# A change to a kernel

A Trainium2 kernel in raw Bass. Each change is traced through the code before it is run; then its result is given, and at the end why.

## The inputs

The reference program's inputs, by name, type and shape:

~~~text
dense_ctx: float32 [1024, 16]
ids: int32 [1024, 32]
tbl_0: float32 [1250, 64]
tbl_1: float32 [1000, 64]
tbl_2: float32 [125000, 64]
tbl_3: float32 [12500, 64]
tbl_4: float32 [12500, 64]
tbl_5: float32 [125000, 64]
tbl_6: float32 [1250, 64]
tbl_7: float32 [12500, 64]
tbl_8: float32 [125000, 64]
tbl_9: float32 [12500, 64]
tbl_10: float32 [1250, 64]
tbl_11: float32 [1000, 64]
tbl_12: float32 [1000, 64]
tbl_13: float32 [12500, 64]
tbl_14: float32 [1000, 64]
tbl_15: float32 [1000, 64]
tbl_16: float32 [1250, 64]
tbl_17: float32 [12500, 64]
tbl_18: float32 [1000, 64]
tbl_19: float32 [12500, 64]
tbl_20: float32 [1250, 64]
tbl_21: float32 [1000, 64]
tbl_22: float32 [12500, 64]
tbl_23: float32 [1250, 64]
tbl_24: float32 [1000, 64]
tbl_25: float32 [1000, 64]
tbl_26: float32 [1250, 64]
tbl_27: float32 [1250, 64]
tbl_28: float32 [1250, 64]
tbl_29: float32 [1000, 64]
tbl_30: float32 [1000, 64]
tbl_31: float32 [1000, 64]
W_top1: float32 [208, 512]
b_top1: float32 [512]
W_top2: float32 [512, 256]
b_top2: float32 [256]
W_top3: float32 [256, 1]
L0_rec_W1: float32 [128, 1024]
L0_rec_b1: float32 [128]
L0_rec_W2: float32 [128, 2048]
L0_rec_b2: float32 [128]
~~~

## The kernel

This version passes the check below. Parts that the changes do not touch are left out, as marked.

~~~python
import numpy as np
import concourse.bass as bass
from concourse import mybir
from contextlib import ExitStack
B, F0, D = 1024, 32, 64
O = 128
HID = 64
DENSE, TOP1, TOP2 = 16, 512, 256
ROWS = [1250, 1000, 125000, 12500, 12500, 125000, 1250, 12500, 125000, 12500, 1250, 1000, 1000, 12500, 1000, 1000,
        1250, 12500, 1000, 12500, 1250, 1000, 12500, 1250, 1000, 1000, 1250, 1250, 1250, 1000, 1000, 1000]
P = 128
N = 1024
HALF = 512
EX = N // D
CH = B // EX
JG = EX // 2
GROUPS = CH // 2
REPS = P // F0
LOOPS = CH // 2 - 1
PAIRS1, PAIRS2 = 2, 8
APART = F0 // 2
KEPT = F0 + APART
# ... lines 23 to 45 stand in the diff
    ctx = ExitStack()
    with ctx:
        def sb(name, shape, dt=F32):
            return ctx.enter_context(nc.sbuf_tensor(name, shape, dt))
        def sem(name):
            return ctx.enter_context(nc.semaphore(name))
        scratch = nc.dram_tensor("field_rows", [CH, KEPT, N], F32, kind="Internal").ap()
        gates = nc.dram_tensor("gates", [CH, 8, 16], I32, kind="Internal").ap()
        ids_sb = sb("ids_sb", [P, B // REPS + JG], I32)
        row_no = sb("row_no", [P, 2, JG // 2], I32)
        gathered = sb("gathered", [P, JG * D])
        fields = sb("fields", [P, N])
        rot = sb("rot", [P, 2, 4, N])
        x1 = sb("x1", [P, N])
        x1_arr = sb("x1_arr", [P, 2, 4, N])
        z = sb("z", [P, 6, 2, N])
# ... lines 62 to 70 stand in the diff
        w5_minus_sb = sb("w5_minus_sb", [P, 1])
        w5_parts = sb("w5_parts", [P, O], F32R)
# ... lines 73 to 79 stand in the diff
        feat_b = sb("feat_b", [P, B])
        wt3_sb = sb("wt3_sb", [P, 2])
        bt1_sb = sb("bt1_sb", [P, 4])
        bt2_sb = sb("bt2_sb", [P, 2])
        h1 = z[:, 0:2, :, :].rearrange("p a b n -> p (a b) n")
        h2 = z[:, 4, :, :]
        staged = z[:, 0, :, :].rearrange("p a n -> p (a n)")
        w2_all = staged[:, 0:2 * PAIRS2 * O].rearrange("p (t o) -> p t o", o=O)
        staged = z[:, 1, 0, :]
        w1b_sb = staged[:, 0:4 * O].rearrange("p (t o) -> p t o", o=O)
        w5_sb = z[:, 1, 1, 0:O]
        w5_high = z2_high[:, 0, 0, 0:O]
        y_sb = z[0:1, 5, 0, :]
# ... lines 93 to 101 stand in the diff
        w2h_ready, w2m_ready, w2_ready = sem("w2h_ready"), sem("w2m_ready"), sem("w2_ready")
        feat_zero, ids_summed = sem("feat_zero"), sem("ids_summed")
        row_ready = sem("row_ready")
        rows_here = sem("rows_here")
        stored0, stored = sem("stored0"), sem("stored")
        fields_here, apart_here = sem("fields_here"), sem("apart_here")
        rot_here = [[sem(f"rot_here{s}_{j}") for j in range(2)] for s in range(2)]
# ... lines 109 to 118 stand in the diff
        sum1_done, sum2_done = sem("sum1_done"), sem("sum2_done")
        kept1, kept2 = sem("kept1"), sem("kept2")
        top_mm, h1_ready, h2_ready, y_ready, y_stored = (sem("top_mm"), sem("h1_ready"), sem("h2_ready"),
                                                         sem("y_ready"), sem("y_stored"))
        block = ctx.enter_context(nc.Block())
        def window(i, k, first, count=F0, step=N):
            return bass.AP(tensor=scratch.tensor, offset=(2 * i + k) * (KEPT * N) + first * N,
                           ap=[[N, count], [step, REPS], [1, N]])
        def store(queue, g, qp, again, done):
            rows, first = (2 * APART, F0) if again else (2 * F0, 0)
            dst = bass.AP(tensor=scratch.tensor, offset=g * (2 * KEPT * N) + qp * (KEPT * N) + first * N,
                          ap=[[JG * D, rows], [1, JG * D]])
            queue.dma_start(dst, gathered[64 * qp:64 * qp + rows, :]).then_inc(done, 16)
        def repeated(u, first, count):
            at = 64 * u + first
            return x1[at:at + count, :].unsqueeze(1).to_broadcast([count, REPS, N])
        @block.sync
        def _(sp):
            sp.dma_start(ids_sb[:], ids).then_inc(ids_here, 16)
            sp.dma_start(base_sb[:], base).then_inc(ids_here, 16)
            sp.dma_start(w1_sb[:], w1a).then_inc(w1_here, 16)
            sp.dma_start(w1b_sb, w1b).then_inc(w1_here, 16)
            sp.dma_start(w5_sb, w1c).then_inc(w1_here, 16)
            sp.dma_start(w5_minus_sb[:], w5_minus).then_inc(w1_here, 16)
            sp.dma_start(b1_sb[:], b1).then_inc(w1_here, 16)
            sp.dma_start(b2_sb[:], b2).then_inc(w1_here, 16)
            sp.dma_start(w2_all, w2).then_inc(w2_here, 16)
            sp.wait_ge(feat_zero, 1)
            sp.dma_start(feat_b[0:DENSE, :], dense).then_inc(dense_here, 16)
            for dst, src in ((wt3_sb, wt3), (bt1_sb, bt1), (bt2_sb, bt2)):
                sp.dma_start(dst[:], src).then_inc(dense_here, 16)
            def load_fields(i, k, dst=fields[:]):
                sp.dma_start(dst, window(i, k, 0, step=0)).then_inc(fields_here, 16)
            def load_apart(i, k):
                sp.dma_start(apart, window(i, k, 0, count=APART, step=0)).then_inc(apart_here, 16)
            def load_rot(i, k, t):
                sp.dma_start(rot[:, k % 2, t, :], window(i, k, 4 * t)).then_inc(rot_here[k % 2][t // 2], 16)
            def spread_x1(i, k, order):
                s = k % 2
                if order == 0:
                    if exists(i, k, 2):
                        sp.wait_ge(z2_ready, PAIRS2 * (2 * i + k - 1))
                    sp.wait_ge(x1_ready, 2 * i + k + 1)
                    for u in range(2):
                        sp.dma_start(x1_arr[:, s, u, :], repeated(u, 0, 32)).then_inc(x1_arr_here[s][0], 16)
                else:
                    for r in range(2):
                        for u in range(2):
                            sp.dma_start(x1_arr[64 * r:64 * r + 64, s, 2 + u, :],
                                         repeated(u, 16 * (1 - r), 16)).then_inc(x1_arr_here[s][1], 16)
            sp.wait_ge(rows_here, 16 * JG)
            for qp in range(2):
                for again in range(2):
                    store(sp, 0, qp, again, stored0)
            sp.wait_ge(stored0, 16 * STORES)
            load_fields(0, 0)
            load_apart(0, 0)
            for t in range(4):
                load_rot(0, 0, t)
            sp.wait_ge(fields_here, 16)
            load_fields(0, 1, dst=x1_arr[:, 1, 0, :])
            for t in range(4):
                load_rot(0, 1, t)
# ... lines 182 to 198 stand in the diff
            phase(0, 1)
            with sp.Fori(1, LOOPS) as i:
                phase(i, 0)
                phase(i, 1)
            for order in range(2):
                spread_x1(LOOPS, 1, order)
            sp.wait_ge(z2_ready, PAIRS2 * (CH - 1))
            for dst, src in ((wt1a_sb, wt1a), (wt1b_sb, wt1b), (wt2_sb, wt2)):
                sp.dma_start(dst, src).then_inc(top_here, 16)
            sp.wait_ge(y_ready, 2)
            sp.dma_start(y, y_sb).then_inc(y_stored, 16)
            sp.wait_ge(y_stored, 16)
        @block.gpsimd
        def _(pool):
            pool.memset(feat_b[:], 0.0).then_inc(feat_zero, 1)
            pool.wait_ge(ids_here, 32)
            pool.tensor_tensor(ids_sb[:], ids_sb[:], base_sb, op=ALU.add).then_inc(ids_summed, 1)
            pool.wait_ge(ids_summed, 1)
# ... lines 217 to 224 stand in the diff
                                            ).then_inc(rows_here, 16)
            def store_group(g):
                pool.wait_ge(rows_here, 16 * JG * (g + 1))
                for qp in range(2):
                    for again in range(2):
                        store(pool, g, qp, again, stored)
            def gate(i, n):
                dst = bass.AP(tensor=gates.tensor, offset=i * (8 * 16) + n * 16, ap=[[16, 1], [1, 16]])
                pool.dma_start(dst, ids_sb[0:1, 0:16]).then_inc(gate_passed, 16)
            def add_leftover(i, k):
                pool.wait_ge(z5_minus_ready, 2 * i + k + 1)
# ... lines 236 to 246 stand in the diff
            gathers(0)
            gathers(1)
            pool.wait_ge(rows_here, 16 * JG)
            row_numbers(1, 0)
            row_numbers(1, 1)
            pool.wait_ge(row_ready, 4)
            pool.wait_ge(stored0, 16 * STORES)
            gathers(0)
            gathers(1)
# ... lines 256 to 279 stand in the diff
            dve.tensor_tensor(w1_sb[:], w1_sb[:], w1b_sb, op=ALU.add).then_inc(w1_ready, 1)
            dve.tensor_copy(w5_high, w5_sb).then_inc(w5h_ready, 1)
            dve.wait_ge(w5h_ready, 1)
            dve.scalar_tensor_tensor(w5_parts[:], w5_high.bitcast(F32), w5_minus_sb[:], w5_sb, op0=ALU.mult,
                                     op1=ALU.add).then_inc(w5_ready, 1)
            dve.wait_ge(w2_here, 16)
            for n, p in enumerate(FULL):
# ... lines 287 to 302 stand in the diff
            def products16(i, k):
                src = source(i, k)
                dve.wait_ge(fields_here, 16 * (2 * i + k + 1))
# ... lines 306 to 311 stand in the diff
                dve.wait_ge(fields_here, 16 * (2 * i + k + 1))
# ... lines 313 to 383 stand in the diff
            with dve.Fori(1, LOOPS) as i:
# ... lines 385 to 404 stand in the diff
                act.wait_ge(mm1_done, 3 * (2 * i + k + 1))
# ... lines 406 to 412 stand in the diff
                    half, at = divmod(e * D, HALF)
                    last = act.activation(ps[rows, half, at:at + D], ps[rows, half, at:at + D], ACT.Relu,
                                          bias=bias[rows, :],
                                          accum_out=sums[rows, e:e + 1])
                return last
            def sum1_begin(i, k):
# ... lines 419 to 427 stand in the diff
                    act.activation(feat_b[rows, bass.ds((2 * i + k) * EX, EX)], sums1[rows, :],
                                   ACT.Copy).then_inc(kept1, 1)
            def sum2(i, k):
                act.wait_ge(mm2_done, PAIRS2 * (2 * i + k + 1))
                rows = slice(0, P)
# ... lines 433 to 463 stand in the diff
            sum1_begin(0, 0)
            sum1_end(0, 0)
            phase(0, 0)
            phase(0, 1)
            with act.Fori(1, LOOPS) as i:
# ... lines 469 to 478 stand in the diff
                    sum2(LOOPS, 1)
                for m in range(4):
                    act.wait_ge(top_mm, TOP_STEPS * half + m + 1)
                    act.activation(h1[:, m, cols], top_banks[m], ACT.Relu,
                                   bias=bt1_sb[:, m:m + 1]).then_inc(h1_ready, 1)
                for m in range(2):
                    act.wait_ge(top_mm, TOP_STEPS * half + 4 + m + 1)
                    act.activation(h2[:, m, cols], top_banks[m], ACT.Relu,
                                   bias=bt2_sb[:, m:m + 1]).then_inc(h2_ready, 1)
                act.wait_ge(top_mm, TOP_STEPS * (half + 1))
                act.activation(y_sb[:, cols], top_banks[2][0:1, :], ACT.Copy).then_inc(y_ready, 1)
# ... lines 490 to 510 stand in the diff
                    for m, (w, tile) in enumerate(products):
                        for half in range(2):
                            last = pe.matmul(ps2[k % 2][:, half, :], w[:, a, :], tile[:, a, half * HALF:(half + 1) * HALF],
# ... lines 514 to 582 stand in the diff
                cols = slice(half * HALF, (half + 1) * HALF)
                pe.wait_ge(kept1, 2 * CH)
                pe.wait_ge(kept2, CH - 1 if half == 0 else CH)
                for m in range(4):
                    if half:
                        pe.wait_ge(y_ready, 1)
                    pe.matmul(top_banks[m], wt1a_sb[:, m * P:(m + 1) * P], feat_a[:, cols], start=True, stop=False)
                    pe.matmul(top_banks[m], wt1b_sb[:, m * P:(m + 1) * P], feat_b[:, cols], start=False,
                              stop=True).then_inc(top_mm, 1)
                pe.wait_ge(h1_ready, 4 * (half + 1))
                for m in range(2):
                    for kt in range(4):
                        last = pe.matmul(top_banks[m], wt2_sb[:, kt, m * P:(m + 1) * P], h1[:, kt, cols],
                                         start=(kt == 0), stop=(kt == 3))
                    last.then_inc(top_mm, 1)
                pe.wait_ge(h2_ready, 2 * (half + 1))
                for kt in range(2):
                    last = pe.matmul(top_banks[2][0:1, :], wt3_sb[:, kt:kt + 1], h2[:, kt, cols],
                                     start=(kt == 0), stop=(kt == 1))
                last.then_inc(top_mm, 1)
def layouts(inputs):
    a = {k: np.asarray(v) for k, v in inputs.items()}
    out = {}
    out["table"] = np.concatenate([a[f"tbl_{f}"] for f in range(F0)])
    out["ids"] = np.ascontiguousarray(a["ids"].reshape(2, 2, B // 4, F0).transpose(0, 3, 1, 2).reshape(P, B // 4))
    out["ids"] = np.concatenate([out["ids"], np.zeros((P, JG), out["ids"].dtype)], axis=1)
    first = np.concatenate([[0], np.cumsum(ROWS)[:-1]]).astype(np.int32)
    base = np.broadcast_to(first[None, :, None, None], (2, F0, 2, B // 4 + JG))
    out["base"] = np.ascontiguousarray(base.reshape(P, -1))
    out["dense"] = np.ascontiguousarray(
        a["dense_ctx"].reshape(2, 2, GROUPS, JG, DENSE).transpose(4, 2, 0, 1, 3).reshape(DENSE, B))
    rows1 = np.r_[0:32, 64:96, 32:64, 96:128]
    w1 = a["L0_rec_W1"][rows1].reshape(O, F0, F0)
    t, i, k = np.ix_(np.arange(4), np.arange(F0), np.arange(REPS))
    one, other = i + 0 * t + 0 * k, (i + 4 * t + k) % F0
    tile = lambda x: np.ascontiguousarray(x.transpose(2, 3, 1, 0).reshape(P, -1, O))
    there, back = w1[:, one, other], w1[:, other, one].copy()
    back[:, 0, :, 0] = 0
    out["w1a"], out["w1b"] = tile(there), tile(back)
    i = np.arange(APART)
    orders = np.stack([w1[:, i, i + APART]] * 2 + [w1[:, i + APART, i]] * 2, axis=-1)
    out["w1c"] = np.ascontiguousarray(np.concatenate([orders.transpose(1, 2, 0).reshape(64, O)] * 2))
    out["w5_minus"] = np.tile(np.array([0, -1], np.float32), P // 2).reshape(P, 1)
    w2 = a["L0_rec_W2"].reshape(O, HID, F0)
    p, u, i, k = np.ix_(np.arange(PAIRS2), np.arange(2), np.arange(F0), np.arange(REPS))
    row = 32 * u + (i + APART * np.array(ARR)[p]) % F0 + 0 * k
    field = (i + 4 * np.array(TILE)[p] + k + 0 * u) % F0
    out["w2"] = np.ascontiguousarray(w2[:, row, field].transpose(3, 4, 1, 2, 0).reshape(P, 2 * PAIRS2, O))
    out["b1"], out["b2"] = a["L0_rec_b1"][rows1].reshape(P, 1), a["L0_rec_b2"].reshape(P, 1)
    wt1 = a["W_top1"]
    out["wt1a"] = np.ascontiguousarray(wt1[HID:HID + O])
    gap = np.zeros((32, TOP1), np.float32)
    out["wt1b"] = np.concatenate([wt1[HID + O:], gap[DENSE:], wt1[0:32], gap, wt1[32:HID]])
    out["bt1"] = np.ascontiguousarray(a["b_top1"].reshape(4, P).T)
    out["wt2"] = np.ascontiguousarray(a["W_top2"].reshape(4, P, TOP2).transpose(1, 0, 2))
    out["bt2"] = np.ascontiguousarray(a["b_top2"].reshape(2, P).T)
    out["wt3"] = np.ascontiguousarray(a["W_top3"].reshape(2, P).T)
    return out
def kernel(**inputs):
    import concourse.bacc as bacc
    from concourse.bass_utils import run_bass_kernel_spmd
    nc = bacc.Bacc("TRN2", target_bir_lowering=False, num_devices=1)
    arrays = layouts(inputs)
    args = {name: nc.dram_tensor(f"in_{name}", x.shape, mybir.dt.from_np(x.dtype), kind="ExternalInput").ap()
            for name, x in arrays.items()}
    out = nc.dram_tensor("out_y", (1, B), mybir.dt.float32, kind="ExternalOutput").ap()
# ... lines 649 to 651 left out
    return np.ascontiguousarray(got.reshape(GROUPS, 2, 2, JG).transpose(1, 2, 0, 3).reshape(B, 1))
~~~

## The check

Each version is built for the chip and then run in the instruction-level simulator with its race detector on. The run must end, and the outputs must be finite and agree with the reference within bounds. A version can fail by a data race, a semaphore race, a deadlock, NaN or inf, wrong values, a read of memory that it has not written, or a refusal by the build. The simulator fills memory that was never written with NaN and refuses most reads of bytes that still belong to an earlier tile.

## Change 1, to the kernel above

~~~diff
--- before.py
+++ after.py
@@ -23,23 +23,24 @@
 STORES = 4
 TILE = (0, 1, 0, 1, 2, 2, 3, 3)
 ARR = (0, 0, 1, 1, 0, 1, 0, 1)
-SUMMED = (0,)
-SPLIT = (3, 5, 7)
-PE_ORDER = (1, 2, 3, 4, 5, 0, 6, 7)
-PARTED = SUMMED + SPLIT
+SUMMED = 0
+SPLIT = (1, 4, 7)
+POOLED = (3, 5)
+HALVED = (1, 3, 4, 5, 7)
+PARTED = (SUMMED,) + HALVED
 FULL = tuple(p for p in range(PAIRS2) if p not in PARTED)
-NS, ND = len(SPLIT), len(SUMMED)
-SLOTS = 2
+NS, NP, NH = len(SPLIT), len(POOLED), len(HALVED)
+PE_ORDER = (2, 1, 3, 4, 0, 6, 5, 7)
 TOP_STEPS = 7
-X1_BEFORE = (0, 2)
 SLOT1 = (2, 3)
 SLOT2 = (0, 1, 4, 5, 2, 3, 5, 4)
-TILE_READ = [max(p for p in range(PAIRS2) if TILE[p] == t) + 1 for t in range(4)]
+HIGH_SLOT = {1: 0, 3: 1, 4: 2, 5: 0, 7: 1}
+HIGH_LAST = {1: (5, 1), 3: (7, 1), 4: (4, 1), 5: (1, 0), 7: (3, 0)}
+LOW_SLOT = {1: 0, 3: 1, 4: 0, 5: 1, 7: 0}
+LOW_LAST = {1: (7, 1), 3: (5, 1), 4: (1, 0), 5: (3, 0), 7: (4, 0)}
 PE_DONE = [PE_ORDER.index(p) + 1 for p in range(PAIRS2)]
 def exists(i, k, back):
     return not isinstance(i, int) or 2 * i + k >= back
-def part_slot(k, n):
-    return (NS * k + n) % SLOTS
 def build(nc, table, ids, base, dense, w1a, w1b, w1c, w5_minus, w2, b1, b2, wt1a, wt1b, bt1, wt2, bt2, wt3, y):
     F32, F32R, I32 = mybir.dt.float32, mybir.dt.float32r, mybir.dt.int32
     ALU, ACT = mybir.AluOpType, mybir.ActivationFunctionType
@@ -62,9 +63,9 @@
         leftover = sb("leftover", [P, N])
         z5, apart = leftover[0:64, :], leftover[64:128, :]
         z5_parts = sb("z5_parts", [P, N], F32R)
-        z2_high = sb("z2_high", [P, SLOTS, 2, N], F32R)
-        z2_low = sb("z2_low", [P, SLOTS, 2, N], F32R)
-        zs = sb("zs", [P, ND, 2, N], F32R)
+        z2_high = sb("z2_high", [P, 3, 2, N], F32R)
+        z2_low = sb("z2_low", [P, 2, 2, N], F32R)
+        zs = sb("zs", [P, 2, N], F32R)
         sums1 = sb("sums1", [P, EX])
         sums2 = sb("sums2", [P, EX])
         w1_sb = sb("w1_sb", [P, 4, O])
@@ -73,7 +74,7 @@
         w2_sb = sb("w2_sb", [P, 2 * len(FULL), O])
         w2_high = sb("w2_high", [P, 2 * len(PARTED), O], F32R)
         w2_low = sb("w2_low", [P, 2 * len(PARTED), O], F32R)
-        w2_minus = sb("w2_minus", [P, 2 * ND, O], F32R)
+        w2_minus = sb("w2_minus", [P, 2, O], F32R)
         b1_sb = sb("b1_sb", [P, 1])
         b2_sb = sb("b2_sb", [P, 1])
         feat_a = sb("feat_a", [P, B])
@@ -93,9 +94,10 @@
         base_sb = z[:, 4, 0, 0:B // REPS + JG].bitcast(I32)
         wt1a_sb, wt1b_sb = rot[:, 0, 0, 0:TOP1], rot[:, 0, 0, TOP1:2 * TOP1]
         wt2_sb = rot[:, 0, 1, :].rearrange("p (t o) -> p t o", o=TOP2)
-        ps1 = [ctx.enter_context(nc.psum_tensor(f"ps1_{s}", [P, 2, HALF], F32)) for s in range(2)]
+        ps1 = ctx.enter_context(nc.psum_tensor("ps1", [P, 2, HALF], F32))
+        rot_ps = ctx.enter_context(nc.psum_tensor("rot_ps", [P, 2, HALF], F32))
         ps2 = [ctx.enter_context(nc.psum_tensor(f"ps2_{s}", [P, 2, HALF], F32)) for s in range(2)]
-        top_banks = [ps1[0][:, 0, :], ps1[0][:, 1, :], ps1[1][:, 0, :], ps1[1][:, 1, :]]
+        top_banks = [ps1[:, 0, :], ps1[:, 1, :], rot_ps[:, 0, :], rot_ps[:, 1, :]]
         ids_here = sem("ids_here")
         w1_here, w2_here, dense_here, top_here = sem("w1_here"), sem("w2_here"), sem("dense_here"), sem("top_here")
         w1_ready, w5h_ready, w5_ready = sem("w1_ready"), sem("w5h_ready"), sem("w5_ready")
@@ -109,10 +111,10 @@
         z1_ready, z5_ready, z5h_ready = sem("z1_ready"), sem("z5_ready"), sem("z5h_ready")
         z5_minus_ready, z5_low_here = sem("z5_minus_ready"), sem("z5_low_here")
         z2_ready, high_ready = sem("z2_ready"), sem("high_ready")
-        low_ready = sem("low_ready")
+        low_ready, pool_low_ready, copy_ready = sem("low_ready"), sem("pool_low_ready"), sem("copy_ready")
         gate_passed = sem("gate_passed")
         minus_ready, minus_used = sem("minus_ready"), sem("minus_used")
-        summed_here = [sem(f"summed_here{d}") for d in range(ND)]
+        summed_here = sem("summed_here")
         mm1_done, mm2_done = sem("mm1_done"), sem("mm2_done")
         x1_ready = sem("x1_ready")
         x1_arr_here = [[sem(f"x1_arr_here{s}_{cp}") for cp in range(2)] for s in range(2)]
@@ -182,17 +184,23 @@
             sp.wait_ge(z5_ready, 1)
             load_apart(0, 1)
             def phase(i, k):
+                done = PAIRS2 * (2 * i + k)
                 if k == 0:
                     sp.wait_ge(stored, 16 * STORES * (i + 1))
+                sp.wait_ge(z5_ready, 2 * i + k + 2)
+                load_apart(i, k + 2)
+                sp.wait_ge(copy_ready, 2 * (2 * i + k) + 1)
+                sp.wait_ge(z2_ready, done + 3)
+                load_rot(i, k + 2, 2)
+                load_rot(i, k + 2, 0)
                 sp.wait_ge(z1_ready, PAIRS1 * (2 * i + k + 2))
-                sp.wait_ge(z5_ready, 2 * i + k + 2)
                 load_fields(i, k + 2)
-                load_apart(i, k + 2)
-                for t in range(4):
-                    if t in X1_BEFORE:
-                        spread_x1(i, k + 1, X1_BEFORE.index(t))
-                    sp.wait_ge(z2_ready, PAIRS2 * (2 * i + k) + TILE_READ[t])
-                    load_rot(i, k + 2, t)
+                sp.wait_ge(z2_ready, done + 4)
+                load_rot(i, k + 2, 1)
+                for order in range(2):
+                    spread_x1(i, k + 1, order)
+                sp.wait_ge(copy_ready, 2 * (2 * i + k) + 2)
+                load_rot(i, k + 2, 3)
             for order in range(2):
                 spread_x1(0, 0, order)
             phase(0, 0)
@@ -217,8 +225,8 @@
             def row_numbers(g, part):
                 cols = bass.ds(g * JG + part * (JG // 2), JG // 2)
                 pool.tensor_copy(row_no[:, part, :], ids_sb[:, cols]).then_inc(row_ready, 1)
-            def gathers(part):
-                for n in range(JG // 2):
+            def gathers(part, begin=0, end=JG // 2):
+                for n in range(begin, end):
                     j = part * (JG // 2) + n
                     pool.indirect_dma_start(gathered[:, j * D:(j + 1) * D], None, table,
                                             bass.IndirectOffsetOnAxis(ap=row_no[:, part, n:n + 1], axis=0)
@@ -236,11 +244,16 @@
                 gate(i, 3 * (k % 2))
                 pool.dma_start(z5_parts[64:128, :].bitcast(F32), z5, accum_op=ALU.add).then_inc(z5_low_here, 16)
             def add_products(i, k):
-                for d, p in enumerate(SUMMED):
-                    pool.wait_ge(minus_used, ND * (2 * i + k) + d + 1)
-                    gate(i, 3 * (k % 2) + d + 1)
-                    pool.dma_start(zs[:, d, :, :].bitcast(F32), z[:, SLOT2[p], :, :],
-                                   accum_op=ALU.add).then_inc(summed_here[d], 16)
+                pool.wait_ge(minus_used, 2 * i + k + 1)
+                gate(i, 3 * (k % 2) + 1)
+                pool.dma_start(zs[:].bitcast(F32), z[:, SLOT2[SUMMED], :, :], accum_op=ALU.add).then_inc(summed_here, 16)
+            def low(i, k, p):
+                last, back = LOW_LAST[p]
+                if exists(i, k, back):
+                    pool.wait_ge(mm2_done, PAIRS2 * (2 * i + k - back) + PE_DONE[last])
+                pool.wait_ge(high_ready, NH * (2 * i + k) + HALVED.index(p) + 1)
+                pool.tensor_tensor(z2_low[:, LOW_SLOT[p], :, :], z[:, SLOT2[p], :, :],
+                                   z2_high[:, HIGH_SLOT[p], :, :].bitcast(F32), op=ALU.subtract).then_inc(pool_low_ready, 1)
             row_numbers(0, 0)
             row_numbers(0, 1)
             pool.wait_ge(row_ready, 2)
@@ -256,24 +269,37 @@
             add_leftover(0, 0)
             store_group(1)
             row_numbers(2, 0)
-            with pool.Fori(0, GROUPS - 2) as i:
+            def group(i):
                 add_leftover(i, 1)
-                add_products(i, 0)
                 pool.wait_ge(stored, 16 * STORES * (i + 1))
                 pool.wait_ge(row_ready, 2 * i + 5)
                 row_numbers(i + 2, 1)
-                gathers(0)
+                gathers(0, 0, 1)
+                add_products(i, 0)
+                gathers(0, 1, 3)
+                low(i, 0, 3)
+                gathers(0, 3, 4)
+                low(i, 0, 5)
+                add_leftover(i, 2)
                 pool.wait_ge(rows_here, 16 * (JG * (i + 2) + JG // 2))
                 pool.wait_ge(row_ready, 2 * i + 6)
-                add_leftover(i, 2)
+                row_numbers(i + 3, 0)
+                gathers(1, 0, 1)
                 add_products(i, 1)
-                row_numbers(i + 3, 0)
-                gathers(1)
+                gathers(1, 1, 3)
+                low(i, 1, 3)
+                gathers(1, 3, 4)
+                low(i, 1, 5)
                 store_group(i + 2)
+            group(0)
+            with pool.Fori(1, GROUPS - 2) as i:
+                group(i)
             for c in range(CH - 4, CH):
                 if c + 1 < CH:
                     add_leftover(c // 2, c % 2 + 1)
                 add_products(c // 2, c % 2)
+                for p in POOLED:
+                    low(c // 2, c % 2, p)
         @block.vector
         def _(dve):
             dve.wait_ge(w1_here, 96)
@@ -287,16 +313,15 @@
                 dve.tensor_copy(w2_sb[:, 2 * n:2 * n + 2, :], w2_all[:, 2 * p:2 * p + 2, :]).then_inc(w2_ready, 1)
             for n, p in enumerate(PARTED):
                 dve.tensor_copy(w2_high[:, 2 * n:2 * n + 2, :], w2_all[:, 2 * p:2 * p + 2, :]).then_inc(w2h_ready, 1)
-            for d, p in enumerate(SUMMED):
-                dve.tensor_scalar(w2_minus[:, 2 * d:2 * d + 2, :], w2_all[:, 2 * p:2 * p + 2, :], -1.0, None,
-                                  op0=ALU.mult).then_inc(w2m_ready, 1)
+            dve.tensor_scalar(w2_minus[:], w2_all[:, 2 * SUMMED:2 * SUMMED + 2, :], -1.0, None,
+                              op0=ALU.mult).then_inc(w2m_ready, 1)
             for n, p in enumerate(PARTED):
                 dve.wait_ge(w2h_ready, n + 1)
                 whole, high = w2_all[:, 2 * p:2 * p + 2, :], w2_high[:, 2 * n:2 * n + 2, :].bitcast(F32)
-                dve.tensor_tensor(w2_low[:, 2 * n:2 * n + 2, :], *((high, whole) if p in SUMMED else (whole, high)),
+                dve.tensor_tensor(w2_low[:, 2 * n:2 * n + 2, :], *((high, whole) if p == SUMMED else (whole, high)),
                                   op=ALU.subtract).then_inc(w2_ready, 1)
             dve.wait_ge(w2_ready, PAIRS2)
-            dve.wait_ge(w2m_ready, ND)
+            dve.wait_ge(w2m_ready, 1)
             dve.wait_ge(w5_ready, 1)
             def source(i, k):
                 return x1_arr[:, 1, 0, :] if isinstance(i, int) and 2 * i + k == 1 else fields[:]
@@ -306,6 +331,7 @@
                 dve.wait_ge(apart_here, 16 * (2 * i + k + 1))
                 if exists(i, k, 1):
                     dve.wait_ge(z5_low_here, 16 * (2 * i + k))
+                    dve.wait_ge(z5h_ready, 2 * i + k)
                 dve.tensor_tensor(z5, src[64:128, :], apart, op=ALU.mult).then_inc(z5_ready, 1)
             def products1(i, k, j):
                 src = source(i, k)
@@ -313,71 +339,75 @@
                 dve.wait_ge(rot_here[k % 2][j], 32 * (i + k // 2 + 1))
                 if exists(i, k, 2):
                     if j == 0:
-                        dve.wait_ge(mm2_done, PAIRS2 * (2 * i + k - 2) + PE_DONE[4])
+                        dve.wait_ge(low_ready, NS * (2 * i + k - 2) + SPLIT.index(4) + 1)
                     else:
-                        dve.wait_ge(low_ready, NS * (2 * i + k - 2) + SPLIT.index(5) + 1)
+                        dve.wait_ge(pool_low_ready, NP * (2 * i + k - 2) + POOLED.index(5) + 1)
                 elif exists(i, k, 1):
-                    dve.wait_ge(mm1_done, j + 1)
+                    dve.wait_ge(mm1_done, 2 * j + 1)
                 dve.tensor_tensor(z[:, SLOT1[j], :, :], src.unsqueeze(1).to_broadcast([P, 2, N]),
                                   rot[:, k % 2, 2 * j:2 * j + 2, :], op=ALU.mult).then_inc(z1_ready, 1)
-            def low(i, k, n):
-                dve.wait_ge(high_ready, NS * (2 * i + k) + n + 1)
-                slot = part_slot(k, n)
-                dve.tensor_tensor(z2_low[:, slot, :, :], z[:, SLOT2[SPLIT[n]], :, :],
-                                  z2_high[:, slot, :, :].bitcast(F32), op=ALU.subtract).then_inc(low_ready, 1)
+            def low(i, k, p):
+                dve.wait_ge(high_ready, NH * (2 * i + k) + HALVED.index(p) + 1)
+                last, back = LOW_LAST[p]
+                if exists(i, k, back):
+                    dve.wait_ge(mm2_done, PAIRS2 * (2 * i + k - back) + PE_DONE[last])
+                dve.tensor_tensor(z2_low[:, LOW_SLOT[p], :, :], z[:, SLOT2[p], :, :],
+                                  z2_high[:, HIGH_SLOT[p], :, :].bitcast(F32), op=ALU.subtract).then_inc(low_ready, 1)
             def tile_free(i, k, p, last):
                 done = PAIRS2 * (2 * i + k)
-                if p in SUMMED:
+                if p == 0:
                     if exists(i, k, 1):
-                        dve.wait_ge(summed_here[SUMMED.index(p)], 16 * (2 * i + k))
-                elif p == 1:
+                        dve.wait_ge(summed_here, 16 * (2 * i + k))
+                elif p in (1, 2):
                     if exists(i, k, 1):
-                        dve.wait_ge(mm2_done, done - PAIRS2 + PE_DONE[1])
-                elif p == 2:
-                    if exists(i, k, 1):
-                        dve.wait_ge(low_ready, NS * (2 * i + k - 1) + SPLIT.index(7) + 1)
+                        dve.wait_ge(low_ready, NS * (2 * i + k - 1) + SPLIT.index((1, 7)[p - 1]) + 1)
                 elif p == 3:
                     if exists(i, k, 1):
                         dve.wait_ge(mm2_done, done - PAIRS2 + PE_DONE[6])
                 elif p == 4:
                     if last:
-                        dve.wait_ge(mm2_done, done - PAIRS2 + PE_DONE[4])
+                        dve.wait_ge(low_ready, NS * (2 * i + k - 1) + SPLIT.index(4) + 1)
                     else:
                         dve.wait_ge(mm1_done, 3 * (2 * i + k + 1) + 1)
                 elif p == 5:
                     if last:
-                        dve.wait_ge(low_ready, NS * (2 * i + k - 1) + SPLIT.index(5) + 1)
+                        dve.wait_ge(pool_low_ready, NP * (2 * i + k - 1) + POOLED.index(5) + 1)
                     else:
-                        dve.wait_ge(mm1_done, 3 * (2 * i + k + 1) + 2)
+                        dve.wait_ge(mm1_done, 3 * (2 * i + k + 2))
                 elif p == 6:
-                    dve.wait_ge(low_ready, NS * (2 * i + k) + SPLIT.index(3) + 1)
+                    dve.wait_ge(pool_low_ready, NP * (2 * i + k) + POOLED.index(3) + 1)
                 else:
                     dve.wait_ge(mm2_done, done + PE_DONE[2])
             def products2(i, k, p, last=False):
                 if p in (ARR.index(0), ARR.index(1)):
                     dve.wait_ge(x1_arr_here[k][ARR[p]], (32, 64)[ARR[p]] * (i + 1))
                 tile_free(i, k, p, last)
+                factor = rot[:, k, TILE[p], :]
+                if TILE[p] >= 2:
+                    dve.wait_ge(copy_ready, 2 * (2 * i + k) + TILE[p] - 1)
+                    factor = rot_ps[:].rearrange("p a n -> p (a n)")
                 dve.tensor_tensor(z[:, SLOT2[p], :, :], x1_arr[:, k, 2 * ARR[p]:2 * ARR[p] + 2, :],
-                                  rot[:, k, TILE[p]:TILE[p] + 1, :].to_broadcast([P, 2, N]),
-                                  op=ALU.mult).then_inc(z2_ready, 1)
-            def phase(i, k):
-                products1(i, k + 1, 0)
-                products2(i, k, 0)
-                if exists(i, k, 1):
-                    low(i, k - 1, 2)
-                products16(i, k + 1)
-                products2(i, k, 1)
-                products1(i, k + 1, 1)
-                products2(i, k, 2)
-                products2(i, k, 3)
-                products2(i, k, 4)
-                low(i, k, 0)
-                products2(i, k, 5)
-                products2(i, k, 6)
+                                  factor.unsqueeze(1).to_broadcast([P, 2, N]), op=ALU.mult).then_inc(z2_ready, 1)
+            def phase(i, k, last=False):
+                if not last:
+                    products1(i, k + 1, 0)
+                    products16(i, k + 1)
+                products2(i, k, 0, last)
+                if exists(i, k, 1):
+                    low(i, k - 1, 7)
+                products2(i, k, 1, last)
+                products2(i, k, 2, last)
+                if not last:
+                    products1(i, k + 1, 1)
+                products2(i, k, 3, last)
                 low(i, k, 1)
-                products2(i, k, 7)
+                products2(i, k, 4, last)
+                products2(i, k, 5, last)
+                low(i, k, 4)
+                products2(i, k, 6, last)
+                products2(i, k, 7, last)
+            products1(0, 0, 0)
             products16(0, 0)
-            products1(0, 0, 0)
             products1(0, 0, 1)
             phase(0, 0)
             phase(0, 1)
@@ -385,20 +415,15 @@
                 phase(i, 0)
                 phase(i, 1)
             phase(LOOPS, 0)
-            products2(LOOPS, 1, 0, last=True)
-            low(LOOPS, 0, 2)
-            for p in range(1, PAIRS2):
-                products2(LOOPS, 1, p, last=True)
-                if p - 1 in SPLIT:
-                    low(LOOPS, 1, SPLIT.index(p - 1))
-            low(LOOPS, 1, 2)
+            phase(LOOPS, 1, last=True)
+            low(LOOPS, 1, 7)
         @block.scalar
         def _(act):
             act.wait_ge(w1_here, 96)
             def high16(i, k):
                 act.wait_ge(z5_ready, 2 * i + k + 1)
                 if exists(i, k, 1):
-                    act.wait_ge(mm1_done, 3 * (2 * i + k))
+                    act.wait_ge(mm1_done, 3 * (2 * i + k - 1) + 2)
                 act.activation(z5_parts[64:128, :], z5, ACT.Copy, scale=-1.0).then_inc(z5_minus_ready, 1)
                 act.activation(z5_parts[0:64, :], z5, ACT.Copy).then_inc(z5h_ready, 1)
             def relu1(i, k):
@@ -406,7 +431,7 @@
                 if exists(i, k, 1):
                     for cp in range(2):
                         act.wait_ge(x1_arr_here[(k + 1) % 2][cp], (32, 64)[cp] * (i + (k + 1) // 2))
-                act.activation(x1[:], ps1[k % 2][:].rearrange("p a n -> p (a n)"), ACT.Relu,
+                act.activation(x1[:], ps1[:].rearrange("p a n -> p (a n)"), ACT.Relu,
                                bias=b1_sb[:]).then_inc(x1_ready, 1)
             def relu_sums(ps, bias, sums, rows, begin=0, end=EX):
                 for e in range(begin, end):
@@ -419,9 +444,9 @@
                 act.wait_ge(x1_ready, 2 * i + k + 1)
                 if exists(i, k, 1):
                     act.wait_ge(kept1, 2 * (2 * i + k))
-                relu_sums(ps1[k % 2], b1_sb, sums1, slice(0, P), 0, EX // 2)
+                relu_sums(ps1, b1_sb, sums1, slice(0, P), 0, EX // 2)
             def sum1_end(i, k):
-                relu_sums(ps1[k % 2], b1_sb, sums1, slice(0, P), EX // 2, EX).then_inc(sum1_done, 1)
+                relu_sums(ps1, b1_sb, sums1, slice(0, P), EX // 2, EX).then_inc(sum1_done, 1)
                 act.wait_ge(sum1_done, 2 * i + k + 1)
                 for first in (32, 96):
                     rows = slice(first, first + 32)
@@ -433,31 +458,40 @@
                 relu_sums(ps2[k % 2], b2_sb, sums2, rows).then_inc(sum2_done, 1)
                 act.wait_ge(sum2_done, 2 * i + k + 1)
                 act.activation(feat_a[:, bass.ds((2 * i + k) * EX, EX)], sums2[:], ACT.Copy).then_inc(kept2, 1)
-            def high(i, k, n):
-                p = SPLIT[n]
+            def high(i, k, p):
                 act.wait_ge(z2_ready, PAIRS2 * (2 * i + k) + p + 1)
-                if n >= SLOTS:
-                    act.wait_ge(mm2_done, PAIRS2 * (2 * i + k) + PE_DONE[SPLIT[n - SLOTS]])
-                elif exists(i, k, 1):
-                    act.wait_ge(mm2_done, PAIRS2 * (2 * i + k - 1) + PE_DONE[SPLIT[NS - SLOTS + n]])
-                act.activation(z2_high[:, part_slot(k, n), :, :], z[:, SLOT2[p], :, :], ACT.Copy).then_inc(high_ready, 1)
-            def minus(i, k, d):
-                p = SUMMED[d]
-                act.wait_ge(z2_ready, PAIRS2 * (2 * i + k) + p + 1)
-                if exists(i, k, 1):
-                    act.wait_ge(mm2_done, PAIRS2 * (2 * i + k - 1) + PE_DONE[p])
-                act.activation(zs[:, d, :, :], z[:, SLOT2[p], :, :], ACT.Copy, scale=-1.0).then_inc(minus_ready, 1)
-            def phase(i, k):
-                minus(i, k, 0)
-                high16(i, k + 1)
+                last, back = HIGH_LAST[p]
+                if exists(i, k, back):
+                    act.wait_ge(mm2_done, PAIRS2 * (2 * i + k - back) + PE_DONE[last])
+                act.activation(z2_high[:, HIGH_SLOT[p], :, :], z[:, SLOT2[p], :, :], ACT.Copy).then_inc(high_ready, 1)
+            def minus(i, k):
+                act.wait_ge(z2_ready, PAIRS2 * (2 * i + k) + SUMMED + 1)
+                if exists(i, k, 1):
+                    act.wait_ge(mm2_done, PAIRS2 * (2 * i + k - 1) + PE_DONE[SUMMED])
+                act.activation(zs[:], z[:, SLOT2[SUMMED], :, :], ACT.Copy, scale=-1.0).then_inc(minus_ready, 1)
+            def copy_rot(i, k, t):
+                act.wait_ge(rot_here[k][1], 32 * (i + 1))
+                if t == 3 or exists(i, k, 1):
+                    act.wait_ge(z2_ready, PAIRS2 * (2 * i + k) + (0, 6)[t - 2])
+                act.activation(rot_ps[:].rearrange("p a n -> p (a n)"), rot[:, k, t, :], ACT.Copy).then_inc(copy_ready, 1)
+            def phase(i, k, last=False):
+                if not last:
+                    high16(i, k + 1)
+                copy_rot(i, k, 2)
+                minus(i, k)
+                high(i, k, 1)
                 if exists(i, k, 1):
                     sum2(i, k - 1)
-                high(i, k, 0)
-                relu1(i, k + 1)
-                sum1_begin(i, k + 1)
-                high(i, k, 1)
-                sum1_end(i, k + 1)
-                high(i, k, 2)
+                high(i, k, 3)
+                if not last:
+                    relu1(i, k + 1)
+                high(i, k, 4)
+                high(i, k, 5)
+                copy_rot(i, k, 3)
+                if not last:
+                    sum1_begin(i, k + 1)
+                    sum1_end(i, k + 1)
+                high(i, k, 7)
             high16(0, 0)
             relu1(0, 0)
             act.wait_ge(dense_here, 64)
@@ -469,10 +503,7 @@
                 phase(i, 0)
                 phase(i, 1)
             phase(LOOPS, 0)
-            minus(LOOPS, 1, 0)
-            sum2(LOOPS, 0)
-            for n in range(NS):
-                high(LOOPS, 1, n)
+            phase(LOOPS, 1, last=True)
             for half in range(2):
                 cols = slice(half * HALF, (half + 1) * HALF)
                 if half == 0:
@@ -490,21 +521,21 @@
         @block.tensor
         def _(pe):
             def pair1(i, k, j):
-                if j == 0 and exists(i, k, 2):
-                    pe.wait_ge(sum1_done, 2 * i + k - 1)
+                if j == 0 and exists(i, k, 1):
+                    pe.wait_ge(sum1_done, 2 * i + k)
                 pe.wait_ge(z1_ready, PAIRS1 * (2 * i + k) + j + 1)
                 for a in range(2):
                     for half in range(2):
-                        last = pe.matmul(ps1[k % 2][:, half, :], w1_sb[:, 2 * j + a, :],
+                        last = pe.matmul(ps1[:, half, :], w1_sb[:, 2 * j + a, :],
                                          z[:, SLOT1[j], a, half * HALF:(half + 1) * HALF],
-                                         start=(j == 0 and a == 0), stop=False)
+                                         start=(j == 0 and a == 0), stop=(j == 1 and a == 1))
                 last.then_inc(mm1_done, 1)
             def apart16(i, k):
                 pe.wait_ge(z5h_ready, 2 * i + k + 1)
                 pe.wait_ge(z5_low_here, 16 * (2 * i + k + 1))
                 for half in range(2):
-                    last = pe.matmul(ps1[k % 2][:, half, :], w5_parts[:], z5_parts[:, half * HALF:(half + 1) * HALF],
-                                     start=False, stop=True)
+                    last = pe.matmul(ps1[:, half, :], w5_parts[:], z5_parts[:, half * HALF:(half + 1) * HALF],
+                                     start=False, stop=False)
                 last.then_inc(mm1_done, 1)
             def parts(i, k, products, begin=False, end=False):
                 for a in range(2):
@@ -514,69 +545,65 @@
                                              start=(begin and a == 0 and m == 0),
                                              stop=(end and a == 1 and m == len(products) - 1))
                 return last
-            def pair2_minus(i, k, d):
-                if d == 0 and exists(i, k, 2):
+            def pair2_minus(i, k):
+                if exists(i, k, 2):
                     pe.wait_ge(sum2_done, 2 * i + k - 1)
-                pe.wait_ge(minus_ready, ND * (2 * i + k) + d + 1)
-                w = slice(2 * d, 2 * d + 2)
-                parts(i, k, [(w2_minus[:, w, :], zs[:, d, :, :]), (w2_low[:, w, :], zs[:, d, :, :])],
-                      begin=(d == 0)).then_inc(minus_used, 1)
+                pe.wait_ge(minus_ready, 2 * i + k + 1)
+                parts(i, k, [(w2_minus, zs), (w2_low[:, 0:2, :], zs)], begin=True).then_inc(minus_used, 1)
             def pair2(i, k, p):
-                if p in SUMMED:
-                    d = SUMMED.index(p)
-                    pe.wait_ge(summed_here[d], 16 * (2 * i + k + 1))
-                    last = parts(i, k, [(w2_high[:, 2 * d:2 * d + 2, :], zs[:, d, :, :])], end=(p == PE_ORDER[-1]))
-                elif p in SPLIT:
-                    n = SPLIT.index(p)
-                    w, slot = slice(2 * (ND + n), 2 * (ND + n) + 2), part_slot(k, n)
-                    z_high, z_low = z2_high[:, slot, :, :], z2_low[:, slot, :, :]
-                    pe.wait_ge(low_ready, NS * (2 * i + k) + n + 1)
+                end = p == PE_ORDER[-1]
+                if p == SUMMED:
+                    pe.wait_ge(summed_here, 16 * (2 * i + k + 1))
+                    last = parts(i, k, [(w2_high[:, 0:2, :], zs)], end=end)
+                elif p in HALVED:
+                    n = PARTED.index(p)
+                    w = slice(2 * n, 2 * n + 2)
+                    z_high, z_low = z2_high[:, HIGH_SLOT[p], :, :], z2_low[:, LOW_SLOT[p], :, :]
+                    if p in POOLED:
+                        pe.wait_ge(pool_low_ready, NP * (2 * i + k) + POOLED.index(p) + 1)
+                    else:
+                        pe.wait_ge(low_ready, NS * (2 * i + k) + SPLIT.index(p) + 1)
                     last = parts(i, k, [(w2_high[:, w, :], z_high), (w2_low[:, w, :], z_high), (w2_high[:, w, :], z_low)],
-                                 end=(p == PE_ORDER[-1]))
+                                 end=end)
                 else:
                     pe.wait_ge(z2_ready, PAIRS2 * (2 * i + k) + p + 1)
                     n = FULL.index(p)
-                    last = parts(i, k, [(w2_sb[:, 2 * n:2 * n + 2, :], z[:, SLOT2[p], :, :])], end=(p == PE_ORDER[-1]))
+                    last = parts(i, k, [(w2_sb[:, 2 * n:2 * n + 2, :], z[:, SLOT2[p], :, :])], end=end)
                 last.then_inc(mm2_done, 1)
             def keep_awake(n):
                 for _ in range(n):
                     pe.matmul(ps2[1][:, 0, :], w2_sb[:, 0, :], w2_sb[:, 0:4, :], start=True, stop=True)
-            def phase(i, k):
-                pair1(i, k + 1, 0)
+            def phase(i, k, last=False):
+                if not last:
+                    pair1(i, k + 1, 0)
                 if exists(i, k, 1):
                     pair2(i, k - 1, PE_ORDER[-1])
-                pair2_minus(i, k, 0)
+                pair2_minus(i, k)
+                if not last:
+                    apart16(i, k + 1)
                 pair2(i, k, PE_ORDER[0])
-                pair1(i, k + 1, 1)
-                apart16(i, k + 1)
+                if not last:
+                    pair1(i, k + 1, 1)
                 for p in PE_ORDER[1:-1]:
                     pair2(i, k, p)
             pe.wait_ge(w1_ready, 1)
             pe.wait_ge(w5_ready, 1)
             pe.wait_ge(w2_ready, PAIRS2)
-            pe.wait_ge(w2m_ready, ND)
+            pe.wait_ge(w2m_ready, 1)
             pe.wait_ge(stored0, 16 * STORES)
             keep_awake(8)
             pair1(0, 0, 0)
+            apart16(0, 0)
             pair1(0, 0, 1)
-            apart16(0, 0)
-            pair1(0, 1, 0)
             keep_awake(2)
-            pair2_minus(0, 0, 0)
-            pair2(0, 0, PE_ORDER[0])
-            pair1(0, 1, 1)
-            apart16(0, 1)
-            for p in PE_ORDER[1:-1]:
-                pair2(0, 0, p)
+            phase(0, 0)
             phase(0, 1)
             with pe.Fori(1, LOOPS) as i:
                 phase(i, 0)
                 phase(i, 1)
             phase(LOOPS, 0)
-            pair2(LOOPS, 0, PE_ORDER[-1])
-            pair2_minus(LOOPS, 1, 0)
-            for p in PE_ORDER:
-                pair2(LOOPS, 1, p)
+            phase(LOOPS, 1, last=True)
+            pair2(LOOPS, 1, PE_ORDER[-1])
             pe.wait_ge(top_here, 48)
             pe.wait_ge(dense_here, 64)
             for half in range(2):
~~~

### Trace

1. Hunks in order.
- Constants: SUMMED 0, SPLIT (1,4,7) on the vector queue, POOLED (3,5) on gpsimd, FULL (2,6), PE_ORDER (2,1,3,4,0,6,5,7), and the slot and last-reader maps.
- Buffers: z2_high has 3 slots, z2_low 2, and zs loses a dimension.
- PSUM: one ps1 and a new rot_ps; top_banks moves onto both.
- Semaphores: pool_low_ready and copy_ready are new, summed_here is single.
- sync: the phase is reordered.
- gpsimd: gathers are split, `low` is added, group(0) is peeled.
- vector: new waits, tiles 2 and 3 are read from rot_ps, phase order changes.
- scalar: copy_rot is added, `high` is map driven.
- tensor: ps1 is single, apart16 sits between the pair1 calls, the tail becomes a phase.

2. Space. The total is near the limit, so bytes per partition are added. ids_sb 1056, row_no 32, gathered 2048, fields 4096, rot 32768, x1 4096, x1_arr 32768, z 49152: 126016. leftover and z5_parts 8192, z2_high 24576, z2_low 16384, zs 8192: 183360. sums 128, w1_sb 2048, w5 516, w2_sb 2048, w2_high and w2_low 12288, w2_minus 1024, biases 8, feats 8192, small tables 32: 209644. "SBUF — State Buffer" in the Trainium skill leaves about 208 KiB. That is about 3,200 bytes spare, enough for padding of a few tiny tensors. PSUM: four tensors of two banks, eight in all.

3. Weights. PARTED = (0,1,3,4,5,7), so w2_high and w2_low hold 12 planes, and PE uses PARTED.index(p). w2_ready gets 2 FULL + 6 PARTED = 8 = PAIRS2. keep_awake reads w2_sb[:, 0:4, :], exactly the four planes present. The sign pairing for SUMMED is kept: (high, whole).

4. One ps1, chunk c. Can pair1 of c+1 overwrite what scalar still reads? `pe.wait_ge(sum1_done, 2 * i + k)` with k+1 needs c+1, which is the end of sum1 for chunk c. mm1_done per chunk is 3c+1 (pair1 0), 3c+2 (apart16), 3c+3 (pair1 1). relu1 waits 3(c+1). high16 of c waits 3(c-1)+2, the previous apart16, correct after the reorder. start is set on j=0, a=0 only, once per bank, so nothing clears the sum midway.

5. z slots. Slot 2: products1(c+1,0) waits low_ready 3(c-1)+2, which is low 4 of c-1; for chunk 1 it waits mm1_done 1. p4 then waits 3(c+1)+1. Slot 3: pool_low_ready 2(c-1)+2, chunk 1 waits mm1_done 3, p5 waits 3(c+2), which is pair1(c+1,1). Slot 0: summed_here 16c. Slot 1: low 1 of c-1. Slot 4: p2 waits low 7 of c-1, p7 waits mm2_done 8c+1, the matmul of p2. Slot 5: p3 waits mm2_done of p6 in c-1 (position 6), p6 waits pool_low 3 of c. The last phase replaces the mm1 waits with the previous chunk's lows, and no chunk 64 product exists. All owners are covered.

6. High and low slots. High slot 0 alternates 1,5; slot 1 3,7; slot 2 only 4. HIGH_LAST names (5,1),(7,1),(4,1),(1,0),(3,0), each the previous occupant. Low slot 0 goes 1,4,7 and slot 1 goes 3,5; LOW_LAST matches. PE's matmul of p waits for its low, so the mm2 wait also covers the subtraction's read. high_ready is issued 1,3,4,5,7, the HALVED order. Two engines increment separate low semaphores, so no count can be met by the wrong one.

7. rot_ps. Can ScalarE write a bank while VectorE reads it? copy_rot(c,2) waits z2_ready 8c (p6 and p7 of c-1 done); c = 0 needs none. copy_rot(c,3) waits 8c+6, so p4 and p5 are done. VectorE waits copy_ready 2c+1 for tile 2 and 2c+2 for tile 3. The collision rule of "PSUM — Partial Sum Buffer" in the Trainium skill is therefore met. Each product has at most one PSUM input. The write is fp32, and the views [P,1024] and [P,2,1024] agree.

8. Reload of rot. load_rot(c+2,2) follows copy_ready 2c+1; tile 0 follows z2_ready 8c+3 (p0, p2); tile 1 follows 8c+4; tile 3 follows copy_ready 2c+2. products1 of c precede these on VectorE's FIFO. For rot_here[k][1], could tile 2's new increment satisfy a stale wait? It is issued only after copy_rot(c,2) saw 32(i+1), so that value was already reached.

9. fields, apart, z5. load_fields follows z1_ready 2(c+2) and z5_ready c+2. z5 is rewritten after z5_low_here 16c' and the new z5h_ready c'. Chunk 1's source in x1_arr is overwritten only after x1_ready 2, which needs its matmuls.

10. Cycle hunt, phase c. VectorE: products1, products16, p0, low 7 of c-1, p1, p2. Low 7 waits high 7 of c-1 and mm2_done 8(c-1)+4, both from phase c-1. TensorE: pair1(c+1,0), pair2(c-1,7), minus, apart16, p2, pair1(c+1,1), then p1. ScalarE: high 3 waits mm2_done 8c, met by pair2(c-1,7). relu1 needs pair1(c+1,1), ahead of p1 on TensorE. high 5 waits 8c+2, needing low 1, which VectorE issues after p3. copy 3 needs p5, and p5 needs only pair1(c+1,1) and copy 2. p6 needs pool low 3, which needs high 3. No circle forms.

11. gpsimd order. group(i) does leftover 2i+1, add_products 2i, lows 3 and 5 of 2i, leftover 2i+2, then the same for 2i+1, then store_group(i+2). apart16 of 2i+2 sits in TensorE phase 2i+1, while low 5 of 2i needs only phase 2i. sync's phase 2i+2 waits stored 64(i+2), met by this store; low 5 of 2i+1 needs nothing from that phase. row_ready runs 2i+5, 2i+6, 2i+7; the rows_here wait 16(8(i+2)+4) precedes any gather of part 1. First: group(0) skips only the absent chunk -1. Last loop i = 29 reads ids columns 256 to 259 of 264. The tail starts at leftover 61, right after 60.

12. Pool's new operands: z, z2_high and z2_low, all SBUF, equal [128,2,1024] shapes, each core within its own partitions. The output is float32r from GpSimd; the Trainium skill does not say whether that rounding is accepted before a matmul. `tensor_tensor` takes fp32 arithmetic there, and the difference is small.

13. Top. rot_ps is written by PE after pair2(63,7), which follows low 7, hence p7's read. ps1 is guarded by kept1 128. Top weights enter rot[:, 0] after z2_ready 504, chunk 62 complete. Slots for h1 and h2 are free by the same matmuls, p0's DMA included. zs passes as a tensor but is indexed in `parts`.

14. Weighing. No fault was found. The riskiest new access is ScalarE's rewrite of rot_ps, closed by `act.wait_ge(z2_ready, PAIRS2 * (2 * i + k) + (0, 6)[t - 2])`. Remaining doubt lies in the narrow space margin and the GpSimd float32r write. The forecast is a pass.

Verdict before the run: it passes the check (chance of passing: 81 in 100).

### Result

The version passed the check. It also gave the right result on a Trainium2 chip.

## Why change 1 passed

A near version failed with a data race:

~~~text
RaceCondition: Single-core race (core 0)
WRITE(leftover) without proper synchronization with prior op READ(leftover) which is Activation instruction #2, but this WRITE is only synchronized with Activation instructions through #1.
Prior Instruction I-956 : ACT Activation out=[dt.float32r@z5_parts_set:[[1024, 64], [1, 1024]]] in=[dt.float32@leftover_set:[[1024, 64], [1, 1024]], 0, 1, 0] func=ActivationFunctionType.Copy  update:S[z5h_ready]++1
[cut]
~~~

From that version to this one:

~~~diff
--- before.py
+++ after.py
@@ -270,5 +270,5 @@
             store_group(1)
             row_numbers(2, 0)
-            with pool.Fori(0, GROUPS - 2) as i:
+            def group(i):
                 add_leftover(i, 1)
                 pool.wait_ge(stored, 16 * STORES * (i + 1))
@@ -292,4 +292,7 @@
                 low(i, 1, 5)
                 store_group(i + 2)
+            group(0)
+            with pool.Fori(1, GROUPS - 2) as i:
+                group(i)
             for c in range(CH - 4, CH):
                 if c + 1 < CH:
@@ -329,4 +332,5 @@
                 if exists(i, k, 1):
                     dve.wait_ge(z5_low_here, 16 * (2 * i + k))
+                    dve.wait_ge(z5h_ready, 2 * i + k)
                 dve.tensor_tensor(z5, src[64:128, :], apart, op=ALU.mult).then_inc(z5_ready, 1)
             def products1(i, k, j):
~~~

The easiest place to break is z5 at chunk 1. `high16` reads it twice on ScalarE: the first read increments `z5_minus_ready`, the second `z5h_ready`. The accumulate DMA waits for `z5_minus_ready`, so `z5_low_here` proves only the first read.

Before the change, `products16(i, k + 1)` followed `products2(i, k, 0)`. That product waits for `x1_arr_here`, hence `x1_ready`, `relu1`, `apart16` and its `z5h_ready` wait, so both reads were finished. Change 1 puts `products16` ahead of that product, right after `products1(i, k + 1, 0)`. From the third chunk on, `products1` still waits for `low_ready` of pair 4, whose `high` is issued after that `high16` on ScalarE. At chunk 1 it waits only for `mm1_done` 1, the first `pair1`, which proves nothing about z5.

The near version lacks `dve.wait_ge(z5h_ready, 2 * i + k)`. Its message names the READ of `leftover` by Activation #2, updating `z5h_ready`, and a WRITE ordered only through Activation #1. The message does not print the writer, but in the code only `products16` writes z5, and Activation #2 belongs to `high16(0, 0)`, so the writer is the vector product of chunk 1. The deciding rule comes from the message and the code: a compute engine's write must be ordered after every earlier read of its bytes by another engine. The third hunk supplies that wait; the peeled `group(0)` does not touch this pair.

The trace in hindsight. The forecast was right. Step 9 met the deciding place, naming "the new z5h_ready c'", but closed it in half a sentence: it did not note that `z5_low_here` covers only the first ScalarE read, nor that `products16` had moved ahead of `products2`. Step 14 ranked the `rot_ps` rewrite as riskiest; its waits do close it. The pass, in the simulator and on the chip, settles the doubts of steps 2 and 12 for this kernel: about 3,200 spare bytes suffice, and the GpSimd float32r write gives a right result. No verdict rested on left-out lines.

To carry over. When a write is moved earlier in its queue, list every reader of the old bytes and check that the remaining waits cover each of them, at the first chunks too, where the `exists` guards drop waits. Of another engine's reads, a DMA's completion proves only those its issuer had waited for.
